# One decoder layer: self-attention, cross-attention and a top-two expert network

A Trainium2 kernel in raw Bass, and a series of changes to it. Each change is traced through the code, then its result is given.

The kernel runs eight batch rounds of self-attention, eight of cross-attention with token routing, and then 39 blocks of 128 rows through the expert layers. The sync engine moves tiles between DRAM and SBUF, the tensor engine multiplies into eight PSUM banks, the scalar engine does exponentials and copies, and the vector engine does maxima, norms and routing arithmetic. Pool adds biases, forms the reciprocal square roots, scatters the routed rows into `routed`, and adds the weighted expert rows back into `out` by indirect DMA. Many buffers come in pairs chosen by `r.side`. Semaphores order the engines, with wait values computed by `Round.count` and `Round.turns`, and drains separate dependent instructions on one engine.

## The inputs

The reference program's inputs, by name, type and shape:

~~~text
x: float32 [8, 256, 256]
ctx_768: float32 [8, 77, 192]
L0_attn_w_qkv: float32 [768, 256]
L0_attn_w_proj: float32 [256, 256]
L0_attn_b_proj: float32 [256]
L0_attn_q_gamma: float32 [16]
L0_attn_q_beta: float32 [16]
L0_attn_k_gamma: float32 [16]
L0_attn_k_beta: float32 [16]
L0_xattn_Wq: float32 [256, 256]
L0_xattn_bq: float32 [256]
L0_xattn_Wk: float32 [192, 256]
L0_xattn_bk: float32 [256]
L0_xattn_Wv: float32 [192, 256]
L0_xattn_bv: float32 [256]
L0_xattn_W1: float32 [256, 512]
L0_xattn_b1: float32 [512]
L0_xattn_W2: float32 [512, 256]
L0_xattn_b2: float32 [256]
L0_ffn_wg: float32 [8, 256]
L0_ffn_w1: float32 [8, 512, 256]
L0_ffn_w3: float32 [8, 512, 256]
L0_ffn_w2: float32 [8, 256, 512]
~~~

## The kernel

This version passes the check below. Parts that the changes do not touch are left out, as marked.

~~~python
from contextlib import ExitStack
import numpy as np
import concourse.bass as bass
from concourse import mybir
from concourse.alu_op_type import AluOpType as ALU
F32, BF16, I32 = mybir.dt.float32, mybir.dt.bfloat16, mybir.dt.int32
ACT = mybir.ActivationFunctionType
X = mybir.AxisListType.X
P = 128
NB, S, D = 8, 256, 256
H, HD = 16, 16
M = 77
TEXT = 192
TT = S // P
KC = D // P
HID = 512
E = 8
TOKENS = NB * S
TERMS = 3
Q_TERM = (0, 0, 0, 1, 1, 2)
K_TERM = (0, 1, 2, 0, 1, 0)
ROWS = HD * len(Q_TERM)
AUG = ROWS + TERMS
GROUP = 4
GROUPS = H // GROUP
LOADS = 16 * 2 * len(Q_TERM)
HEADS = [8 * c + 2 * j + half for c in range(2) for half in range(2) for j in range(4)]
ROW = D + 1 + E
REGION = TOKENS + P
BLOCKS = 2 * TOKENS // P + E - 1
SPARE = E * REGION
LOW = -3.0e38
MAGIC = float(0x5F3759DF)
NEWTON = 3
class Round:
    def __init__(self, own, pair=None):
        self.own, self.pair, self.side = own, pair, own % 2
    def count(self, per, more=0):
        known = per * self.own + more
        return known if self.pair is None else self.pair * (2 * per) + known
    def turns(self, per, more=0):
        known = per * (self.own // 2) + more
        return known if self.pair is None else self.pair * per + known
    def next(self):
        return Round(self.own + 1, self.pair)
    def previous(self):
        return Round(self.own - 1, self.pair)
    @property
    def first(self):
        return self.pair is None and self.own == 0
    @property
    def final(self):
        return self.pair is None and self.own == BLOCKS - 1
    @property
    def last(self):
        return self.pair is None and self.own == NB - 1
# ... lines 57 to 64 left out
def blocks(eng, body, last=False):
    body(Round(0))
    with eng.Fori(0, (BLOCKS - 1) // 2 - last) as pair:
        body(Round(1, pair))
        body(Round(2, pair))
    if last:
        body(Round(BLOCKS - 2))
        body(Round(BLOCKS - 1))
def wait(eng, sem, value):
    if not isinstance(value, int) or value > 0:
        eng.wait_ge(sem, value)
def decoder_layer(nc, t, out):
    ctx = ExitStack()
    with ctx:
        def sb(name, shape, dt=F32):
            return ctx.enter_context(nc.sbuf_tensor(name, shape, dt))
        def sem(name):
            return ctx.enter_context(nc.semaphore(name))
        qk_terms = nc.dram_tensor("qk_terms", [NB, 2 * TERMS * KC, P, S], BF16, kind="Internal").ap()
        x1_dram = nc.dram_tensor("x1_dram", [NB, P, TT, D], F32, kind="Internal").ap()
        q2_terms = nc.dram_tensor("q2_terms", [NB, TERMS * KC, P, S], BF16, kind="Internal").ap()
        k2_terms = nc.dram_tensor("k2_terms", [NB, TERMS * KC, P, M], BF16, kind="Internal").ap()
        v2_dram = nc.dram_tensor("v2_dram", [NB, M, H * 2 * HD], F32, kind="Internal").ap()
        routed = nc.dram_tensor("routed", [SPARE + P, ROW], F32, kind="Internal").ap()
        early = sb("early", [P, E * 3 * 2 * HID])
        moe = early[:, :].rearrange("p (e n) -> p e n", e=E)
        used = [0]
        def carve(words):
            at = used[0]
            used[0] += words
            assert used[0] <= E * 3 * 2 * HID
            return early[:, at:at + words]
# ... lines 97 to 144 left out
        q2both = sb("q2both", [P, 2 * KC, S])
        q2f, q2rest = q2both[:, 0:KC, :], q2both[:, KC:, :]
        hidT = q2both[:, :, :]
        q2T = [sb(f"q2T{i}", [P, TERMS, KC, S], BF16) for i in range(2)]
# ... lines 149 to 153 left out
        mT = sb("mT", [TERMS * H, S], BF16)
        rows3 = [sb(f"rows3_{i}", [P, TT, ROW]) for i in range(2)]
        token_ids = sb("token_ids", [P, NB * TT], I32)
        logits = sb("logits", [P, TT, E])
        first_of = sb("first_of", [P, E])
        pick = [sb(f"pick{i}", [P, TT, E]) for i in range(2)]
        key = sb("key", [P, TT, E])
        best = [sb(f"best{i}", [P, TT]) for i in range(2)]
        chosen = sb("chosen", [P, TT, E], BF16)
        gap = sb("gap", [P, TT])
        share = [sb(f"share{i}", [P, TT]) for i in range(2)]
        top = sb("top", [P, TT])
        ranks = sb("ranks", [P, TT, E])
        taken = [sb(f"taken{i}", [P, TT, E]) for i in range(2)]
        filled = sb("filled", [P, E])
        posf = sb("posf", [P, TT, 2])
        pos = [sb(f"pos{i}", [P, TT * 2], I32) for i in range(2)]
        tokens = sb("tokens", [P, 1], I32)
        padding = sb("padding", [P, ROW])
        region_at = sb("region_at", [P, E])
        block_at = sb("block_at", [P, BLOCKS])
        filled_i = sb("filled_i", [P, E], I32)
        count_i = sb("count_i", [P, E], I32)
        ends_f = sb("ends_f", [P, E])
        step_f = sb("step_f", [P, E])
        flat_p = probs[:, :, :, :].rearrange("p a b c -> p (a b c)")
        past = flat_p[:, 0:BLOCKS * (E + 1)].rearrange("p (b e) -> p b e", e=E + 1)
        of_block = flat_p[:, 512:512 + BLOCKS * E].rearrange("p (b e) -> p b e", e=E)
        scaled = flat_p[:, 1024:1024 + BLOCKS * E].rearrange("p (b e) -> p b e", e=E)
        block_f = flat_p[:, 1536:1536 + 2 * BLOCKS].rearrange("p (a b) -> p a b", a=2)
        block_i = flat_p[:, 2048:2048 + 2 * BLOCKS].rearrange("p (a b) -> p a b", a=2).bitcast(I32)
        flat_q = [q[:, :, :].rearrange("p h s -> p (h s)").bitcast(F32) for q in qst]
        xs = [f[:, 0:ROW] for f in flat_q]
        xsT = [f[:, 288:288 + D].rearrange("p (k c) -> p k c", k=KC) for f in flat_q]
        act1 = [f[:, 544:544 + HID] for f in flat_q]
# ... lines 189 to 191 left out
        weighted = [f[:, 512:512 + D] for f in flat_k]
        gates = [f[:, 768:768 + E] for f in flat_k]
        gate = [f[:, 776:777] for f in flat_k]
        moments = sb("moments", [P, TT, 6])
# ... lines 196 to 199 left out
        bank = [ctx.enter_context(nc.psum_tensor(f"bank{i}", [P, 512], F32)) for i in range(8)]
# ... lines 201 to 216 left out
        def attention_sems(tag):
            return {n: sem(f"{tag}_{n}") for n in (
                "sq", "max", "mterms", "mTps", "mT", "st", "exp", "av", "attn", "vpad")} | {
                n: [sem(f"{tag}_{n}{i}") for i in range(2)] for n in ("stack", "aug")}
        A = attention_sems("a")
        a_res = [sem("a_res0"), sem("a_res1")]
        a_resb, a_proj, a_x1, a_var, a_rstd, a_xn = (sem(n) for n in (
            "a_resb", "a_proj", "a_x1", "a_var", "a_rstd", "a_xn"))
        a_x1st = [sem("a_x1st0"), sem("a_x1st1")]
        a_xTps, a_xT, a_q2ps, a_q2f, a_q2t = (sem(n) for n in (
            "a_xTps", "a_xT", "a_q2ps", "a_q2f", "a_q2t"))
        a_q2st = [sem("a_q2st0"), sem("a_q2st1")]
        C = attention_sems("c")
        loaded2 = sem("loaded2")
        c_res = [sem("c_res0"), sem("c_res1")]
        c_v2 = [sem("c_v20"), sem("c_v21")]
        c_out = [sem("c_out0"), sem("c_out1")]
        c_moe = sem("c_moe")
        (c_resb, c_h, c_hT, c_y, c_x2, c_var, c_rstd, c_xn, c_xTps, c_xT, c_logit, c_lg, c_mask, c_gap, c_ed,
         c_rank, c_rk, c_pos, c_gates) = (sem("c_" + n) for n in (
             "resb", "h", "hT", "y", "x2", "var", "rstd", "xn", "xTps", "xT", "logit", "lg", "mask", "gap", "ed",
             "rank", "rk", "pos", "gates"))
        c_scatter = [sem("c_scatter0"), sem("c_scatter1")]
        m_filled, m_table, m_pad = sem("m_filled"), sem("m_table"), sem("m_pad")
        m_xs = [sem("m_xs0"), sem("m_xs1")]
        m_xTps, m_xT, m_h, m_silu, m_hid, m_hTps, m_hT, m_y, m_w = (sem("m_" + n) for n in (
            "xTps", "xT", "h", "silu", "hid", "hTps", "hT", "y", "w"))
        m_added = sem("m_added")
        block = ctx.enter_context(nc.Block())
        weights = [("wqkv", wqkv), ("angles", angles), ("affine", affine), ("identf", identf[:]),
                   ("ident", ident[:]), ("ctxT", ctxT), ("wk", wk), ("wv", wv), ("wp", wp[:]), ("wq", wq[:]), ("bias_q", bias_q[:]),
                   ("bias_p", bias_p[:])]
        later = [("w1", w1[:]), ("w2", w2[:]), ("wg", wg[:]), ("below", below[:]), ("bias_2", bias_2[:]),
                 ("bias_1", bias_1[:]), ("ones", ones[:]), ("token_ids", token_ids[:]),
                 ("first_of", first_of[:]), ("region_at", region_at[:]), ("block_at", block_at[:]),
                 ("padding", padding[:])]
        def rsqrt_on_pool(pool, n=TT):
            for step in range(NEWTON):
                if step:
                    pool.drain()
                nc.gpsimd.tensor_tensor(newton[:], rstd[:], rstd[:], ALU.mult)
                pool.drain()
                nc.gpsimd.tensor_tensor(newton[:], newton[:], vareps[:], ALU.mult)
                pool.drain()
                nc.gpsimd.tensor_scalar(newton[:], newton[:], -0.5, 1.5, ALU.mult, ALU.add)
                pool.drain()
                last = nc.gpsimd.tensor_tensor(rstd[:], rstd[:], newton[:], ALU.mult)
            return last
# ... lines 265 to 275 left out
        def norm_into(dst, src):
            for tt in range(TT):
                last = nc.vector.tensor_scalar(dst[:, tt, 0:D], src[:, tt, :], stats[:, tt, 0:1],
                                               rstd[:, tt:tt + 1], ALU.subtract, ALU.mult)
            return last
# ... lines 281 to 290 left out
        def dve_max(dve, A, r, slot, keys):
            dve.wait_ge(A["sq"], r.count(H, slot + 1))
            if slot == 0:
                wait(dve, A["mterms"], r.count(1))
            nc.vector.tensor_reduce(maxes[:, HEADS[slot], :],
                                    bank[slot % 2][:, 0:TT * keys].rearrange("p (t k) -> p t k", t=TT),
                                    axis=X, op=ALU.max).then_inc(A["max"], 1)
        def dve_split_max(dve, A, r):
            dve.drain()
# ... lines 300 to 308 left out
        def pe_max_rows(pe, A, r):
            pe.wait_ge(A["mterms"], r.count(1, 1))
            wait(pe, A["mT"], r.count(1))
            for qt in range(TT):
                last = nc.tensor.transpose(bank16[7][:, qt * P:(qt + 1) * P],
                                           mterms[:, qt, :, :].rearrange("p a h -> p (a h)"), ident[:])
            last.then_inc(A["mTps"], 1)
        def act_max_rows(act, A, r):
            act.wait_ge(A["mTps"], r.count(1, 1))
            if not (r.pair is None and r.own == 0):
                act.wait_ge(A["aug"][1 - r.side], r.previous().turns(16 * TERMS, 16 * TERMS))
            nc.scalar.copy(mT[:], bank16[7][0:TERMS * H, 0:S]).then_inc(A["mT"], 1)
        def sp_max_rows(sp, A, r):
            sp.wait_ge(A["mT"], r.count(1, 1))
            for a in range(TERMS):
                sp.dma_start(qst[r.side][ROWS + a:ROWS + a + 1, :, :], mT[a * H:(a + 1) * H, :]
                             ).then_inc(A["aug"][r.side], 16)
# ... lines 326 to 336 left out
        def act_exp(act, A, r, g, keys):
            tiles, size = (keys + P - 1) // P, min(P, keys)
            wait(act, A["av"], r.count(GROUPS, g - 1))
            for slot in range(g * GROUP, (g + 1) * GROUP):
                act.wait_ge(A["st"], r.count(H, slot + 1))
                nc.scalar.activation(probs[0:size, g % 2, slot % GROUP, 0:tiles * S],
                                     bank[2 + slot % 2][0:size, 0:tiles * S], ACT.Exp).then_inc(A["exp"], 1)
# ... lines 344 to 360 left out
        def dve_attn(dve, A, r, next_done):
            dve.wait_ge(A["av"], r.count(GROUPS, GROUPS))
            wait(dve, next_done, r.count(1))
            nc.vector.reciprocal(recip[:], bank[5][:, :].rearrange("p (c s) -> p c s", c=2))
            dve.drain()
            nc.vector.tensor_tensor(attnT[:], bank[4][:, :].rearrange("p (c s) -> p c s", c=2),
                                    recip[:], ALU.mult).then_inc(A["attn"], 1)
        @block.sync
        def _(sp):
# ... lines 370 to 386 left out
            def project(r):
                sp.wait_ge(p_qT, r.count(2 * TT, 2 * TT))
                sp.dma_start(qk_terms[r.count(1)].rearrange("n p s -> p n s"), qkT[r.side]
                             ).then_inc(p_store[r.side], 16)
# ... lines 391 to 401 left out
            def residual(r):
                wait(sp, a_x1, r.count(1, -1))
                sp.dma_start(resid[r.side][:], t["x"][:, bass.ds(r.count(TT), TT), :]
                             ).then_inc(a_res[r.side], 16)
            def store_tail(r):
                sp.wait_ge(a_x1, r.count(1, 1))
                sp.dma_start(x1_dram[r.count(1)], x_new[r.side][:]).then_inc(a_x1st[r.side], 16)
                sp.wait_ge(a_q2t, r.count(1, 1))
                sp.dma_start(q2_terms[r.count(1)].rearrange("n p s -> p n s"),
                             q2T[r.side][:, :, :, :].rearrange("p a c s -> p (a c) s")
                             ).then_inc(a_q2st[r.side], 16)
# ... lines 413 to 438 left out
            def load_values2(r):
                wait(sp, C["av"], r.count(GROUPS, -GROUPS))
                sp.dma_start(v2pad[r.side][0:M, 0, :, :].rearrange("p h d -> p (h d)"), v2_dram[r.count(1)]
                             ).then_inc(c_v2[r.side], 16)
                wait(sp, c_x2, r.count(1, -1))
                sp.dma_start(resid[r.side][:], x1_dram[r.count(1)]).then_inc(c_res[r.side], 16)
            def store_out(r):
                sp.wait_ge(c_x2, r.count(1, 1))
                sp.dma_start(out[bass.ds(r.count(S), S), :].rearrange("(t p) c -> p t c", p=P),
                             x_new[r.side][:]).then_inc(c_out[r.side], 16)
            load_stack2(Round(0))
            sp_max_rows(sp, C, Round(0))
            def cross_round(r):
                if not r.last:
                    load_stack2(r.next())
                load_values2(r)
                sp.dma_start(moe[:, bass.ds(r.count(1), 1), :], t["moe"][:, bass.ds(r.count(1), 1), :]
                             ).then_inc(c_moe, 16)
                if not r.last:
                    sp_max_rows(sp, C, r.next())
                if not r.first:
                    store_out(r.previous())
            rounds(sp, cross_round, ends=2)
            store_out(Round(NB - 1))
            sp.dma_start(routed[SPARE:SPARE + P, :], padding[:]).then_inc(m_pad, 16)
            sp.wait_ge(m_filled, 1)
            for e in range(E):
                at = sp.value_load(filled_i[0:1, e:e + 1], min_val=e * REGION, max_val=e * REGION + TOKENS)
                sp.dma_start(routed[bass.ds(at, P), :], padding[:]).then_inc(m_pad, 16)
            sp.wait_ge(m_pad, 16 * (E + 1))
            for i in range(2):
                sp.wait_ge(c_scatter[i], 16 * 2 * TT * NB // 2)
            sp.wait_ge(m_table, 1)
            def block_rows(r):
                wait(sp, m_added, r.count(16, -16))
                at = sp.value_load(block_i[0:1, 0, bass.ds(r.count(1), 1)], min_val=0, max_val=SPARE)
                sp.dma_start(xs[r.side], routed[bass.ds(at, P), :]).then_inc(m_xs[r.side], 16)
            blocks(sp, block_rows)
        @block.gpsimd
        def _(pool):
# ... lines 479 to 499 left out
            def rotate(r):
                wait(pool, p_terms, r.count(1))
                for tt in range(TT):
# ... lines 503 to 510 left out
                    shift = tables[:, 2, tt, :, :].unsqueeze(2).broadcast_to([P, 2, H, HD])
                    nc.gpsimd.tensor_tensor(dst, dst, shift, ALU.add).then_inc(p_rot, 1)
            rounds(pool, rotate)
            def spread_values(r):
                pool.wait_ge(p_vsb, r.count(1, 1))
                wait(pool, A["av"], r.count(GROUPS, -GROUPS))
                src = values[:, bass.ds(r.count(TT), TT), :].rearrange("p t (h two d) -> p t h two d", two=2, d=HD)
                dst = vpad[r.side].rearrange("p t (h two) d -> p t h two d", two=2)
                for half in range(2):
                    last = nc.gpsimd.tensor_copy(dst[:, :, :, half, half * HD:(half + 1) * HD],
                                                 src[:, :, :, half, :])
                last.then_inc(A["vpad"], 1)
            def self_round(r):
                if not r.last:
                    spread_values(r.next())
                pool.wait_ge(a_res[r.side], r.turns(16, 16))
                nc.gpsimd.tensor_tensor(resid[r.side][:], resid[r.side][:],
                                        bias_p[:, :].unsqueeze(1).broadcast_to([P, TT, D]),
                                        ALU.add).then_inc(a_resb, 1)
                if not r.first:
                    pool.wait_ge(a_var, r.previous().count(1, 1))
                    rsqrt_on_pool(pool).then_inc(a_rstd, 1)
            spread_values(Round(0))
            rounds(pool, self_round)
            pool.wait_ge(a_var, NB)
            rsqrt_on_pool(pool).then_inc(a_rstd, 1)
            pool.wait_ge(loaded2, 16 * len(later))
            def send(r):
                pool.wait_ge(c_pos, r.count(1, 1))
                pool.wait_ge(c_xn, r.count(1, 1))
                nc.gpsimd.tensor_tensor(rows3[r.side][:, :, D + 1:], pick[0][:], pick[1][:],
                                        ALU.add).then_inc(c_gates, 1)
                pool.drain()
                for tt in range(TT):
                    for i in range(2):
                        at = tt * 2 + i
                        nc.gpsimd.indirect_dma_start(
                            out=routed, in_=rows3[r.side][:, tt, :], in_offset=None,
                            out_offset=bass.IndirectOffsetOnAxis(ap=pos[r.side][:, at:at + 1], axis=0),
                        ).then_inc(c_scatter[r.side], 16)
            def cross_round(r):
                pool.wait_ge(c_res[r.side], r.turns(16, 16))
                nc.gpsimd.tensor_tensor(resid[r.side][:], resid[r.side][:],
                                        bias_2[:, :].unsqueeze(1).broadcast_to([P, TT, D]),
                                        ALU.add).then_inc(c_resb, 1)
                if not r.first:
                    pool.wait_ge(c_var, r.previous().count(1, 1))
                    rsqrt_on_pool(pool).then_inc(c_rstd, 1)
                if not (r.pair is None and r.own < 2):
                    send(r.previous().previous())
            rounds(pool, cross_round, ends=2)
            pool.wait_ge(c_var, NB)
            rsqrt_on_pool(pool).then_inc(c_rstd, 1)
            send(Round(NB - 2))
            send(Round(NB - 1))
            for i in range(2):
                pool.wait_ge(c_out[i], 16 * NB // 2)
            def add_rows(r):
                wait(pool, m_added, r.count(16))
                pool.wait_ge(m_w, r.count(1, 1))
                nc.gpsimd.tensor_tensor(tokens[:], xs[r.side][:, D:D + 1].bitcast(I32),
                                        onesrow[:, 0, HD:HD + 1].bitcast(I32), ALU.add)
                pool.drain()
                nc.gpsimd.indirect_dma_start(
                    out=out, in_=weighted[r.side], in_offset=None,
                    out_offset=bass.IndirectOffsetOnAxis(ap=tokens[:], axis=0),
                    bounds_check=TOKENS - 1, oob_is_err=False, compute_op=ALU.add).then_inc(m_added, 16)
            blocks(pool, add_rows)
            pool.wait_ge(m_added, 16 * BLOCKS)
        @block.scalar
        def _(act):
            for i in range(4):
                act.wait_ge(s_k2ps, i + 1)
                nc.scalar.copy(k2f[:, i * (NB * M // 2):(i + 1) * (NB * M // 2)],
                               bank[(5, 7)[i % 2]][:, 0:NB * M // 2]).then_inc(s_k2f, 1)
            act.wait_ge(s_ones, 1)
            for b in range(NB):
                act.wait_ge(s_v2ps, b + 1)
# ... lines 589 to 595 left out
            def evacuate_xT(r):
                act.wait_ge(p_xTps, r.count(1, 1))
                wait(act, p_v, r.count(1, -1))
                nc.scalar.copy(xnT[r.side], bank[6][:, :].rearrange("p (k s) -> p k s", k=KC)).then_inc(p_xT, 1)
# ... lines 600 to 625 left out
            def tail(r, step):
# ... lines 627 to 630 left out
                if step == 3:
                    act.wait_ge(a_q2ps, r.count(1, 1))
                    wait(act, a_q2t, r.count(1))
                    for c in range(KC):
                        last = nc.scalar.activation(q2f[:, c, :], bank[6][:, c * S:(c + 1) * S], ACT.Identity,
# ... lines 636 to 638 left out
            def self_round(r):
                for g in range(GROUPS):
                    act_exp(act, A, r, g, S)
                    if not r.first:
                        tail(r.previous(), g)
                if not r.last:
                    act_max_rows(act, A, r.next())
# ... lines 646 to 652 left out
                    for c in range(HID // P):
                        last = nc.scalar.activation(hidT[:, c, :], bank[6 + c // 2][:, (c % 2) * S:(c % 2 + 1) * S],
                                                    ACT.Relu, bias=bias_1[:, c:c + 1])
                    last.then_inc(c_hT, 1)
                if step == 3:
                    act.wait_ge(c_xTps, r.count(1, 1))
                    wait(act, c_logit, r.count(1))
                    nc.scalar.copy(xn2T[:], bank[7][:, :].rearrange("p (k s) -> p k s", k=KC)).then_inc(c_xT, 1)
            def shares(r):
                act.wait_ge(c_gap, r.count(1, 1))
                nc.scalar.activation(share[1][:], gap[:], ACT.Exp).then_inc(c_ed, 1)
            act.wait_ge(loaded2, 16 * len(later))
            act.wait_ge(a_q2t, NB)
            act_max_rows(act, C, Round(0))
            def cross_round(r):
                for g in range(GROUPS):
                    act_exp(act, C, r, g, M)
                    if not r.first:
                        tail(r.previous(), g)
                    if g == 1 and not (r.pair is None and r.own < 2):
                        shares(r.previous().previous())
                if not r.last:
                    act_max_rows(act, C, r.next())
            rounds(act, cross_round, ends=2)
            for g in range(GROUPS):
# ... lines 678 to 681 left out
            def rows_in(r):
                act.wait_ge(m_xTps, r.count(1, 1))
                wait(act, m_h, r.count(1, -1))
                nc.scalar.copy(xsT[r.side], bank[0][:, 0:D].rearrange("p (k c) -> p k c", k=KC)).then_inc(m_xT, 1)
            def silu(r):
                act.wait_ge(m_h, r.count(1, 1))
                wait(act, m_hid, r.count(1, -1))
                nc.scalar.activation(act1[r.side], bank[2 + 2 * r.side][:, :], ACT.Silu).then_inc(m_silu, 1)
            def hidden(r):
                act.wait_ge(m_hTps, r.count(1, 1))
                wait(act, m_y, r.count(1, -1))
                nc.scalar.copy(hidT2[r.side], bank[1][:, :].rearrange("p (k c) -> p k c", k=HID // P)
                               ).then_inc(m_hT, 1)
            rows_in(Round(0))
            silu(Round(0))
            def expert_block(r):
                if not r.final:
                    rows_in(r.next())
                hidden(r)
                if not r.final:
                    silu(r.next())
            blocks(act, expert_block, last=True)
        @block.vector
        def _(dve):
# ... lines 706 to 761 left out
            def project(r):
# ... lines 763 to 794 left out
                for a in range(TERMS - 1):
# ... lines 796 to 799 left out
                    last = nc.vector.tensor_tensor(direct if a == 0 else terms[r.side][:, :, 2, :], direct,
                                                   terms[r.side][:, :, a, :], ALU.subtract)
                last.then_inc(p_terms, 1)
            rounds(dve, project)
# ... lines 804 to 808 left out
                    nc.vector.tensor_tensor(x_new[r.side][:], bank[6][:, :].rearrange("p (t c) -> p t c", t=TT),
                                            resid[r.side][:], ALU.add).then_inc(a_x1, 1)
                    dve.drain()
                    moments_of(dve, x_new[r.side], 1e-5).then_inc(a_var, 1)
                if step == 1:
                    dve.wait_ge(a_rstd, r.count(1, 1))
                    wait(dve, a_xTps, r.count(1))
                    norm_into(xn2, x_new[r.side]).then_inc(a_xn, 1)
            def split_queries(r):
                dve.wait_ge(a_q2f, r.count(1, 1))
                wait(dve, a_q2st[r.side], r.turns(16))
                parts = q2T[r.side]
                nc.vector.tensor_copy(parts[:, 0, :, :], q2f)
                dve.drain()
                nc.vector.tensor_tensor(q2rest, q2f, parts[:, 0, :, :], ALU.subtract)
                dve.drain()
                nc.vector.tensor_copy(parts[:, 1, :, :], q2rest)
                dve.drain()
                nc.vector.tensor_tensor(parts[:, 2, :, :], q2rest, parts[:, 1, :, :],
                                        ALU.subtract).then_inc(a_q2t, 1)
            for slot in range(H):
                dve_max(dve, A, Round(0), slot, S)
            dve_split_max(dve, A, Round(0))
            nc.vector.tensor_scalar(bias_q[:], bias_q[:], HD ** -0.5, None, ALU.mult)
            def self_round(r):
                for g in range(GROUPS):
                    if not r.last:
                        for slot in range(g * GROUP, (g + 1) * GROUP):
                            dve_max(dve, A, r.next(), slot, S)
                    if not r.first:
                        tail(r.previous(), g)
# ... lines 840 to 848 left out
            def tail(r, step):
                if step == 1:
                    dve.wait_ge(c_y, r.count(1, 1))
                    dve.wait_ge(c_resb, r.count(1, 1))
                    wait(dve, c_out[r.side], r.turns(16))
                    nc.vector.tensor_tensor(x_new[r.side][:], bank[6][:, :].rearrange("p (t c) -> p t c", t=TT),
                                            resid[r.side][:], ALU.add).then_inc(c_x2, 1)
                    dve.drain()
                    moments_of(dve, x_new[r.side], 1e-5).then_inc(c_var, 1)
                if step == 2:
                    dve.wait_ge(c_rstd, r.count(1, 1))
                    wait(dve, c_scatter[r.side], r.turns(16 * 2 * TT))
                    norm_into(rows3[r.side], x_new[r.side]).then_inc(c_xn, 1)
            def choose(r):
                wait(dve, c_gates, r.count(1))
                dve.wait_ge(c_logit, r.count(1, 1))
                nc.vector.tensor_copy(logits[:], bank[6][:, 0:TT * E].rearrange("p (t e) -> p t e", t=TT)
                                      ).then_inc(c_lg, 1)
                for i in range(2):
                    dve.drain()
                    nc.vector.tensor_reduce(best[i][:], logits[:], axis=X, op=ALU.max)
                    dve.drain()
                    nc.vector.tensor_tensor(key[:], logits[:], best[i][:, :].unsqueeze(2).broadcast_to([P, TT, E]),
                                            ALU.is_ge)
                    dve.drain()
                    nc.vector.tensor_tensor(key[:], key[:], first_of[:, :].unsqueeze(1).broadcast_to([P, TT, E]),
                                            ALU.mult)
                    dve.drain()
                    nc.vector.tensor_reduce(top[:], key[:], axis=X, op=ALU.max)
                    dve.drain()
                    nc.vector.tensor_tensor(pick[i][:], key[:], top[:, :].unsqueeze(2).broadcast_to([P, TT, E]),
                                            ALU.is_equal)
                    dve.drain()
                    if i == 0:
                        nc.vector.scalar_tensor_tensor(logits[:], pick[0][:], LOW, logits[:], ALU.mult, ALU.add)
                nc.vector.tensor_tensor(gap[:], best[1][:], best[0][:], ALU.subtract).then_inc(c_gap, 1)
                nc.vector.tensor_tensor(chosen[:], pick[0][:], pick[1][:], ALU.add).then_inc(c_mask, 1)
            def place(r):
                dve.wait_ge(c_ed, r.count(1, 1))
# ... lines 888 to 891 left out
                nc.vector.tensor_tensor(share[1][:], share[1][:], share[0][:], ALU.mult)
                dve.wait_ge(c_rank, r.count(1, 1))
                counted = bank[7][:, 0:(TT + 1) * E].rearrange("p (t e) -> p t e", e=E)
                nc.vector.tensor_tensor(ranks[:], counted[:, 0:TT, :],
                                        filled[:, :].unsqueeze(1).broadcast_to([P, TT, E]), ALU.add)
                dve.drain()
                nc.vector.tensor_tensor(filled[:], filled[:], counted[:, TT, :], ALU.add).then_inc(c_rk, 1)
                rows = rows3[r.side]
                nc.vector.tensor_copy(rows[:, :, D:D + 1].bitcast(I32),
                                      token_ids[:, bass.ds(r.count(TT), TT)].unsqueeze(2))
                for i in range(2):
                    nc.vector.tensor_tensor(taken[i][:], pick[i][:], ranks[:], ALU.mult)
                dve.drain()
                for i in range(2):
                    nc.vector.tensor_reduce(posf[:, :, i], taken[i][:], axis=X, op=ALU.add)
                    nc.vector.tensor_tensor(pick[i][:], pick[i][:],
                                            share[i][:, :].unsqueeze(2).broadcast_to([P, TT, E]), ALU.mult)
                dve.drain()
                nc.vector.tensor_copy(pos[r.side][:, :].rearrange("p (t i) -> p t i", t=TT), posf[:]
                                      ).then_inc(c_pos, 1)
            dve.wait_ge(loaded2, 16 * len(later))
            nc.vector.tensor_copy(filled[:], region_at[:])
            for slot in range(H):
                dve_max(dve, C, Round(0), slot, M)
            dve_split_max(dve, C, Round(0))
            def cross_round(r):
                for g in range(GROUPS):
                    if not r.last:
                        for slot in range(g * GROUP, (g + 1) * GROUP):
                            dve_max(dve, C, r.next(), slot, M)
                    if not r.first:
                        tail(r.previous(), g)
                    if g == 2 and not (r.pair is None and r.own < 2):
                        place(r.previous().previous())
                if not r.last:
                    dve_split_max(dve, C, r.next())
                dve_attn(dve, C, r, c_h)
                if not r.first:
                    choose(r.previous())
# ... lines 931 to 955 left out
            nc.vector.scalar_tensor_tensor(step_f[:, 1:], ends_f[:, 0:E - 1], -float(P), step_f[:, 1:],
                                           ALU.mult, ALU.add)
            nc.vector.tensor_tensor(of_block, past[:, :, 0:E], past[:, :, 1:], ALU.subtract)
            dve.drain()
            nc.vector.tensor_tensor(scaled, of_block, step_f[:, :].unsqueeze(1).broadcast_to([P, BLOCKS, E]),
                                    ALU.mult)
            nc.vector.tensor_reduce(block_f[:, 1, :], past[:, :, 1:], axis=X, op=ALU.add)
            dve.drain()
            nc.vector.tensor_reduce(block_f[:, 0, :], scaled, axis=X, op=ALU.add)
            nc.vector.tensor_scalar(block_f[:, 1, :], block_f[:, 1, :], float(E - 1), None, ALU.min)
            dve.drain()
            nc.vector.scalar_tensor_tensor(block_f[:, 0, :], block_at[:], float(P), block_f[:, 0, :],
                                           ALU.mult, ALU.add)
            dve.drain()
            nc.vector.tensor_scalar(scaled[:, :, 0], block_f[:, 0, :], -1.0, float(SPARE), ALU.mult, ALU.add)
            dve.drain()
            nc.vector.tensor_tensor(scaled[:, :, 0], scaled[:, :, 0], past[:, :, E], ALU.mult)
            dve.drain()
            nc.vector.tensor_tensor(block_f[:, 0, :], block_f[:, 0, :], scaled[:, :, 0], ALU.add)
            dve.drain()
            nc.vector.tensor_copy(block_i, block_f[:]).then_inc(m_table, 1)
            def weigh_gates(r):
                dve.wait_ge(m_xs[r.side], r.turns(16, 16))
                nc.vector.tensor_tensor(gates[r.side], xs[r.side][:, D + 1:],
                                        of_block[:, bass.ds(r.count(1), 1), :].rearrange("p o e -> p (o e)"),
                                        ALU.mult)
                dve.drain()
                nc.vector.tensor_reduce(gate[r.side], gates[r.side], axis=X, op=ALU.add)
            def multiply(r):
                dve.wait_ge(m_silu, r.count(1, 1))
                wait(dve, m_hTps, r.count(1, -1))
                nc.vector.tensor_tensor(hid[r.side], act1[r.side], bank[3 + 2 * r.side][:, :], ALU.mult
                                        ).then_inc(m_hid, 1)
# ... lines 989 to 1000 left out
        def _(pe):
# ... lines 1002 to 1140 left out
            def route(r):
# ... lines 1142 to 1147 left out
                last.then_inc(c_logit, 1)
            def rank(r):
                pe.wait_ge(c_mask, r.count(1, 1))
                nc.tensor.matmul(bank[7][:, 0:E], below[:], chosen[:, 0, :], start=True, stop=True)
# ... lines 1152 to 1154 left out
                nc.tensor.matmul(bank[7][:, 2 * E:3 * E], ones[:], chosen[:, 1, :], start=False,
                                 stop=True).then_inc(c_rank, 1)
            for slot in range(H):
                pe_score(pe, C, Round(0), slot, M, k2st)
            pe_max_rows(pe, C, Round(0))
            def cross_round(r):
                for g in range(GROUPS):
                    pe_exponents(pe, C, r, g, M, k2st)
                    if not r.last:
                        for slot in range(g * GROUP, (g + 1) * GROUP):
                            pe_score(pe, C, r.next(), slot, M, k2st)
                    if g == 3 and not (r.pair is None and r.own < 2):
                        pe.wait_ge(c_rk, r.previous().count(1))
                    if not r.first:
                        tail(r.previous(), g)
                    if g == 2 and not (r.pair is None and r.own < 2):
                        rank(r.previous().previous())
                    if g == 1:
                        pe.wait_ge(c_v2[r.side], r.turns(16, 16))
                    if g > 0:
                        pe_values(pe, C, r, g - 1, M, v2pad)
                if not r.last:
                    wait(pe, c_xT, r.count(1))
                    pe_max_rows(pe, C, r.next())
                pe_values(pe, C, r, GROUPS - 1, M, v2pad)
                if not r.first:
                    route(r.previous())
            rounds(pe, cross_round, ends=2)
            for g in range(GROUPS):
                if g == 3:
                    pe.wait_ge(c_rk, NB - 1)
                tail(Round(NB - 1), g)
                if g == 2:
# ... lines 1188 to 1195 left out
            pe.wait_ge(c_lg, NB)
            pe.wait_ge(c_rk, NB)
            pe.wait_ge(m_table, 1)
            def rows_in(r):
                pe.wait_ge(m_xs[r.side], r.turns(16, 16))
                wait(pe, m_xT, r.count(1))
                for k in range(KC):
                    last = nc.tensor.transpose(bank[0][:, k * P:(k + 1) * P], xs[r.side][:, k * P:(k + 1) * P],
                                               identf[:])
                last.then_inc(m_xTps, 1)
# ... lines 1206 to 1235 left out
            def expert_block(r):
                if not r.final:
                    rows_in(r.next())
                turn_hidden(r)
                if not r.final:
                    first_layer(r.next())
                second_layer(r)
            blocks(pe, expert_block, last=True)
def layouts(x, ctx, w):
    def rows(a, pieces):
        return np.ascontiguousarray(a.reshape(pieces, P, -1).transpose(1, 0, 2))
    def spread(a):
        return np.ascontiguousarray(np.broadcast_to(a, (P,) + a.shape))
    swap = np.r_[HD // 2:HD, 0:HD // 2]
    freq = 1.0 / np.float32(10000.0) ** (np.arange(HD // 2, dtype=np.float32) / np.float32(HD // 2))
    emb = np.outer(np.arange(S, dtype=np.float32), freq.astype(np.float32)).astype(np.float32)
    emb = np.concatenate([emb, emb], -1)
    sign = np.where(np.arange(HD) < HD // 2, -1.0, 1.0)
    cos = np.cos(emb).astype(np.float32).reshape(TT, P, HD).transpose(1, 0, 2)
    sin = (np.sin(emb) * sign).astype(np.float32).reshape(TT, P, HD).transpose(1, 0, 2)
    gamma = np.stack([w["attn_q_gamma"], w["attn_k_gamma"]])
    beta = np.stack([w["attn_q_beta"], w["attn_k_beta"]])
    pad = KC * P - TEXT - 1
    def padded(weight, bias):
        return rows(np.concatenate([weight, bias[None], np.zeros((pad, D), np.float32)]), KC)
    columns = ctx.reshape(NB * M, TEXT).T
    bf16 = mybir.dt.np(BF16)
    token = np.arange(P)
    padding = np.zeros((P, ROW), np.int32)
    padding[:, D] = TOKENS + token
    up = [w["ffn_" + n].transpose(0, 2, 1).reshape(E, KC, P, HID) for n in ("w1", "w3")]
    down = w["ffn_w2"].transpose(0, 2, 1).reshape(E, HID // P, P, D)
    experts = [a.transpose(2, 0, 1, 3).reshape(P, E, -1) for a in (*up, down)]
    return {
        "moe": np.ascontiguousarray(np.concatenate(experts, -1)),
        "w1": rows(w["xattn_W1"], KC),
        "w2": rows(w["xattn_W2"], HID // P),
        "wg": rows(w["ffn_wg"].T, KC),
        "bias_1": np.ascontiguousarray(w["xattn_b1"].reshape(HID // P, P).T),
        "bias_2": spread(w["xattn_b2"]),
        "below": np.triu(np.ones((P, P)), 1).astype(bf16),
        "ones": np.ones((P, P), bf16),
        "token_ids": (np.arange(NB * TT)[None, :] * P + token[:, None]).astype(np.int32),
        "first_of": spread(np.arange(E, 0, -1).astype(np.float32)),
        "region_at": spread((np.arange(E) * REGION).astype(np.float32)),
        "block_at": spread(np.arange(BLOCKS).astype(np.float32)),
        "padding": padding.view(np.float32),
        "x": rows(x.reshape(TOKENS, D), NB * TT),
        "wqkv": rows(w["attn_w_qkv"].T, KC),
        "angles": np.ascontiguousarray(np.stack([cos, sin], 1)),
        "affine": spread(np.stack([gamma, gamma[:, swap], beta, beta[:, swap]])),
        "identf": np.eye(P, dtype=np.float32),
        "ident": np.eye(P).astype(bf16),
        "ctxT": rows(np.concatenate([columns, np.ones((1, NB * M), np.float32),
                                     np.zeros((pad, NB * M), np.float32)]), KC),
        "wk": padded(w["xattn_Wk"], w["xattn_bk"]),
        "wv": padded(w["xattn_Wv"], w["xattn_bv"]),
        "wp": rows(w["attn_w_proj"].T, KC),
        "wq": rows(w["xattn_Wq"], KC),
        "bias_q": np.ascontiguousarray(w["xattn_bq"].reshape(KC, P).T),
        "bias_p": spread(w["attn_b_proj"]),
    }
def kernel(**inputs):
# ... lines 1299 to 1304 left out
    tiles = {k: nc.dram_tensor("in_" + k, a.shape, mybir.dt.from_np(a.dtype), kind="ExternalInput").ap()
             for k, a in arrays.items()}
    out = nc.dram_tensor("out", (TOKENS, D), F32, kind="ExternalOutput").ap()
# ... lines 1308 to 1311 left out
~~~

## The check

Each version is built for the chip and then run in the instruction-level simulator with its race detector on. The run must end, and the outputs must be finite and agree with the reference within bounds. A version can fail by a data race (a PSUM bank conflict among them), a semaphore race, a deadlock, NaN or inf, wrong values, a read of memory that it has not written, or a refusal by the build. The simulator fills memory that was never written with NaN and refuses most reads of bytes that still belong to an earlier tile.

## Change 1, to the kernel above

~~~diff
--- before.py
+++ after.py
@@ -168,7 +168,6 @@
         filled = sb("filled", [P, E])
         posf = sb("posf", [P, TT, 2])
         pos = [sb(f"pos{i}", [P, TT * 2], I32) for i in range(2)]
-        tokens = sb("tokens", [P, 1], I32)
         padding = sb("padding", [P, ROW])
         region_at = sb("region_at", [P, E])
         block_at = sb("block_at", [P, BLOCKS])
@@ -233,9 +232,9 @@
         c_out = [sem("c_out0"), sem("c_out1")]
         c_moe = sem("c_moe")
         (c_resb, c_h, c_hT, c_y, c_x2, c_var, c_rstd, c_xn, c_xTps, c_xT, c_logit, c_lg, c_mask, c_gap, c_ed,
-         c_rank, c_rk, c_pos, c_gates) = (sem("c_" + n) for n in (
+         c_rank, c_rk, c_pos) = (sem("c_" + n) for n in (
              "resb", "h", "hT", "y", "x2", "var", "rstd", "xn", "xTps", "xT", "logit", "lg", "mask", "gap", "ed",
-             "rank", "rk", "pos", "gates"))
+             "rank", "rk", "pos"))
         c_scatter = [sem("c_scatter0"), sem("c_scatter1")]
         m_filled, m_table, m_pad = sem("m_filled"), sem("m_table"), sem("m_pad")
         m_xs = [sem("m_xs0"), sem("m_xs1")]
@@ -538,9 +537,6 @@
             def send(r):
                 pool.wait_ge(c_pos, r.count(1, 1))
                 pool.wait_ge(c_xn, r.count(1, 1))
-                nc.gpsimd.tensor_tensor(rows3[r.side][:, :, D + 1:], pick[0][:], pick[1][:],
-                                        ALU.add).then_inc(c_gates, 1)
-                pool.drain()
                 for tt in range(TT):
                     for i in range(2):
                         at = tt * 2 + i
@@ -568,12 +564,9 @@
             def add_rows(r):
                 wait(pool, m_added, r.count(16))
                 pool.wait_ge(m_w, r.count(1, 1))
-                nc.gpsimd.tensor_tensor(tokens[:], xs[r.side][:, D:D + 1].bitcast(I32),
-                                        onesrow[:, 0, HD:HD + 1].bitcast(I32), ALU.add)
-                pool.drain()
                 nc.gpsimd.indirect_dma_start(
                     out=out, in_=weighted[r.side], in_offset=None,
-                    out_offset=bass.IndirectOffsetOnAxis(ap=tokens[:], axis=0),
+                    out_offset=bass.IndirectOffsetOnAxis(ap=xs[r.side][:, D:D + 1].bitcast(I32), axis=0),
                     bounds_check=TOKENS - 1, oob_is_err=False, compute_op=ALU.add).then_inc(m_added, 16)
             blocks(pool, add_rows)
             pool.wait_ge(m_added, 16 * BLOCKS)
@@ -860,7 +853,6 @@
                     wait(dve, c_scatter[r.side], r.turns(16 * 2 * TT))
                     norm_into(rows3[r.side], x_new[r.side]).then_inc(c_xn, 1)
             def choose(r):
-                wait(dve, c_gates, r.count(1))
                 dve.wait_ge(c_logit, r.count(1, 1))
                 nc.vector.tensor_copy(logits[:], bank[6][:, 0:TT * E].rearrange("p (t e) -> p t e", t=TT)
                                       ).then_inc(c_lg, 1)
@@ -907,8 +899,8 @@
                     nc.vector.tensor_tensor(pick[i][:], pick[i][:],
                                             share[i][:, :].unsqueeze(2).broadcast_to([P, TT, E]), ALU.mult)
                 dve.drain()
-                nc.vector.tensor_copy(pos[r.side][:, :].rearrange("p (t i) -> p t i", t=TT), posf[:]
-                                      ).then_inc(c_pos, 1)
+                nc.vector.tensor_copy(pos[r.side][:, :].rearrange("p (t i) -> p t i", t=TT), posf[:])
+                nc.vector.tensor_tensor(rows[:, :, D + 1:], pick[0][:], pick[1][:], ALU.add).then_inc(c_pos, 1)
             dve.wait_ge(loaded2, 16 * len(later))
             nc.vector.tensor_copy(filled[:], region_at[:])
             for slot in range(H):
@@ -1261,8 +1253,8 @@
     columns = ctx.reshape(NB * M, TEXT).T
     bf16 = mybir.dt.np(BF16)
     token = np.arange(P)
-    padding = np.zeros((P, ROW), np.int32)
-    padding[:, D] = TOKENS + token
+    words = np.zeros((P, ROW), np.int32)
+    words[:, D] = TOKENS + token
     up = [w["ffn_" + n].transpose(0, 2, 1).reshape(E, KC, P, HID) for n in ("w1", "w3")]
     down = w["ffn_w2"].transpose(0, 2, 1).reshape(E, HID // P, P, D)
     experts = [a.transpose(2, 0, 1, 3).reshape(P, E, -1) for a in (*up, down)]
@@ -1279,7 +1271,7 @@
         "first_of": spread(np.arange(E, 0, -1).astype(np.float32)),
         "region_at": spread((np.arange(E) * REGION).astype(np.float32)),
         "block_at": spread(np.arange(BLOCKS).astype(np.float32)),
-        "padding": padding.view(np.float32),
+        "padding": words.view(np.float32),
         "x": rows(x.reshape(TOKENS, D), NB * TT),
         "wqkv": rows(w["attn_w_qkv"].T, KC),
         "angles": np.ascontiguousarray(np.stack([cos, sin], 1)),
~~~

The gate add into `rows3` moves from `send` to `place` on the vector engine, `c_gates` and `tokens` disappear, the add-back scatter takes its offsets straight from `xs`, and a host array is renamed. Two things are to be checked: whether `c_pos` covers every write of `pos` and `rows3` that `send` transmits, and whether `xs[r.side]` keeps its token words until the scatter in `add_rows` completes.

`place` fills column `D` of `rows3`, then `pos[r.side]`, and now the eight columns from `D + 1`. `pick` is scaled ahead of the last `dve.drain()`; the `pos` copy follows, and the gate add comes last with `then_inc(c_pos, 1)`. The Trainium skill's PSUM page makes VectorE's queue strict FIFO and fires an attached increment on completion, so `c_pos` stands behind all three writes. Columns `0:D` are covered by `c_xn`. The `c_scatter` wait in `tail(r, 2)` precedes `place(r)` in the same queue, so the scatter of two rounds earlier has left the buffer. In cross round 2 `place(0)` reads `pick` before `choose(1)` rewrites it, on one engine and with `dve.drain()` between the two.

For block b, `block_rows` waits for `m_added` at 16·(b − 1). `add_rows` issues scatter b only at 16·b, so one is in flight and that count means scatters 0 to b − 2 are complete. The side last served block b − 2, so its token words outlast their scatter. The deleted Pool add read the same column behind the same `m_w` wait, and that column already holds the row numbers as int32, from `token_ids` in `place` and from `words` for padding rows.

Verdict: it passes the check.

Result: the version passed the check.

## Change 2, to the kernel above

~~~diff
--- before.py
+++ after.py
@@ -860,7 +860,6 @@
                     wait(dve, c_scatter[r.side], r.turns(16 * 2 * TT))
                     norm_into(rows3[r.side], x_new[r.side]).then_inc(c_xn, 1)
             def choose(r):
-                wait(dve, c_gates, r.count(1))
                 dve.wait_ge(c_logit, r.count(1, 1))
                 nc.vector.tensor_copy(logits[:], bank[6][:, 0:TT * E].rearrange("p (t e) -> p t e", t=TT)
                                       ).then_inc(c_lg, 1)
~~~

The change deletes the wait on `c_gates` at the head of `choose`, while `send` still adds `pick[0]` and `pick[1]` and still increments that semaphore. Two things are to be checked: whether the gate columns of `rows3[r.side]` are complete before the scatter in `send` reads them, and whether `choose` overwrites `pick` only after the add in `send` has read the earlier round's values.

In `send` the Pool add writes the columns from `D + 1` of `rows3[r.side]`, `pool.drain()` follows, and then come four indirect DMAs. A drain, by the Trainium skill's PSUM page, waits for the engine to go fully idle. The gate columns are complete before the scatters read them.

For `pick`, take cross round 2. Pool runs `rsqrt_on_pool(pool).then_inc(c_rstd, 1)` and next `send(0)`, whose add reads `pick[0]`. The vector engine runs `tail(1, 2)`, which waits for `c_rstd` at 2, then `place(0)`, `dve_attn` and `choose(1)`, which writes `pick[0]`. The `c_rstd` wait reaches exactly to the Pool instruction ahead of the add.

From the add onward Pool signals `c_gates`, then `c_scatter[0]`, then the next round's `c_resb`. After `place(0)`, `dve_attn` waits on `C["av"]` and `c_h`, and `choose(1)` on `c_logit`. With the `c_gates` wait deleted, the vector engine may put round 1's choices into `pick[0]` while Pool is still adding round 0's gates. The write races with that read.

Verdict: it fails with a data race.

Result: the version failed with a data race.

~~~text
RaceCondition: Single-core race (core 0)
WRITE(pick0) without proper synchronization with prior op READ(pick0) which is Pool instruction #221, but this WRITE is only synchronized with Pool instructions through #220.
Prior Instruction I-1139 :  PL TensorTensor wait:S[c_xn]>=R[Pool_tmp_1135] out=[dt.float32@rows3_0_set+257:[[530, 128], [265, 2], [1, 8]]] in=[dt.float32@pick0_set:[[16, 128], [1, 16]], dt.float32@pick1_set:[[16, 128], [1, 16]]] op=AluOpType.add  update:S[c_gates]++1
Current Instruction I-3301 : DVE TensorTensor out=[dt.float32@pick0_set:[[16, 128], [1, 16]]] in=[dt.float32@key_set:[[16, 128], [1, 16]], dt.float32@top_set:[[2, 128], [1, 2], [0, 8]]] op=AluOpType.is_equal 
~~~

## Change 3, to the kernel above

~~~diff
--- before.py
+++ after.py
@@ -568,12 +568,9 @@
             def add_rows(r):
                 wait(pool, m_added, r.count(16))
                 pool.wait_ge(m_w, r.count(1, 1))
-                nc.gpsimd.tensor_tensor(tokens[:], xs[r.side][:, D:D + 1].bitcast(I32),
-                                        onesrow[:, 0, HD:HD + 1].bitcast(I32), ALU.add)
-                pool.drain()
                 nc.gpsimd.indirect_dma_start(
                     out=out, in_=weighted[r.side], in_offset=None,
-                    out_offset=bass.IndirectOffsetOnAxis(ap=tokens[:], axis=0),
+                    out_offset=bass.IndirectOffsetOnAxis(ap=xs[r.side][:, D:D + 1].bitcast(I32), axis=0),
                     bounds_check=TOKENS - 1, oob_is_err=False, compute_op=ALU.add).then_inc(m_added, 16)
             blocks(pool, add_rows)
             pool.wait_ge(m_added, 16 * BLOCKS)
~~~

The change drops the add and drain that filled `tokens` in `add_rows`, and points the indirect DMA's offsets at column `D` of `xs[r.side]` instead. Two things are to be checked: whether those words are the same integers that the add with `onesrow` produced, and whether `block_rows` refills `xs[r.side]` only after the scatter using those offsets has completed.

`place` copies `token_ids` as int32 into column `D` of `rows3`. Element (p, 2b + t) is (2b + t)·128 + p, the row that `store_out` gives that token under `"(t p) c -> p t c"`. Padding rows carry 2048 to 2175, above `bounds_check` at 2047. The scatter into `routed` and the load in `block_rows` are F32 to F32 DMAs, so the bits arrive unchanged. Column `D` of `xs` already holds the row numbers, and an add of one constant word could preserve them only as zero. The deleted drain fenced the write of `tokens`, which is gone too; the column is read behind the same `m_w` wait that the add had.

Scatter b is issued only when `m_added` is 16·b, and the Trainium skill's DMA page says that only the full 16 means all data landed. `block_rows` refills for block b at 16·(b − 1), when scatters 0 to b − 2 are complete. Block 2, for example, waits for 16, which is scatter 0, the last user of `xs[0]`. The offsets stay in place for as long as their scatter needs them.

Verdict: it passes the check.

Result: the version passed the check.
